# A change to a kernel

A Trainium2 kernel in raw Bass. Each change is traced through the code before it is run; then its result is given, and at the end why.

## The inputs

From the reference program:

~~~python
kernel_name = 'mk_flamingo_gated_d2_seqx_r4_b286a4'
~~~

The reference program's inputs, by name, type and shape:

~~~text
x: float32 [4, 1024, 256]
ctx_1024: float32 [4, 77, 256]
mask_BxS_ff1: float32 [4, 1024]
mask_BxS2_ik0: int32 [4, 77]
g_xattn: float32 [2]
g_ffn: float32 [2]
L0_xattn_Ws: float32 [256, 256]
L0_xattn_W: float32 [256, 256]
L0_xattn_w: float32 [256, 1]
L0_xattn_b: float32 [1, 256]
L0_xattn_Wcw: float32 [1, 256]
L0_xattn_bcw: float32 [1]
L0_xattn_Wcb: float32 [1, 256]
L0_xattn_bcb: float32 [1]
L0_ffn_W: float32 [256, 256]
L0_ffn_b: float32 [256]
L0_ffn_lora_down: float32 [4, 100]
L0_ffn_lora_up: float32 [50, 4]
L0_ffn_down_aux: float32 [100, 256]
L0_ffn_up_aux: float32 [256, 50]
L1_xattn_Wq: float32 [256, 256]
L1_xattn_bq: float32 [256]
L1_xattn_Wk: float32 [256, 256]
L1_xattn_bk: float32 [256]
L1_xattn_Wv: float32 [256, 256]
L1_xattn_bv: float32 [256]
L1_xattn_Wo: float32 [256, 256]
L1_xattn_bo: float32 [256]
L1_ffn_router_w: float32 [16, 256]
L1_ffn_bias: float32 [16]
L1_ffn_gate_w: float32 [16, 256, 256]
L1_ffn_up_w: float32 [16, 256, 256]
L1_ffn_down_w: float32 [16, 256, 256]
L1_ffn_sh_gate_w: float32 [256, 512]
L1_ffn_sh_up_w: float32 [256, 512]
L1_ffn_sh_down_w: float32 [512, 256]
~~~

## The kernel

This version passes the check below. Parts that the changes do not touch are left out, as marked.

~~~python
from contextlib import ExitStack
from dataclasses import dataclass
import numpy as np
import concourse.bass as bass
from concourse import mybir
F32 = mybir.dt.float32
F16 = mybir.dt.float16
I32 = mybir.dt.int32
ALU = mybir.AluOpType
ACT = mybir.ActivationFunctionType
AX = mybir.AxisListType.X
P = 128
D = 256
KC = D // P
B, S, TXT = 4, 1024, 77
TOK = 512
NT = TOK // P
STEPS = B * S // TOK
HALVES = S // TOK
# ... lines 20 to 23 left out
PCH = -(-PAIRS // P)
ROWS = [min(P, PAIRS - P * k) for k in range(PCH)]
GRP = -(-TXT // 4)
SL = 4 * GRP
E, NG, EPG, TOPG, TOPK = 16, 4, 4, 2, 4
EX = E + 2
# ... lines 30 to 32 left out
HRING = 8
SETS = 2 * GRP
SLOTS = 3 * EX
SOFT, FILM, KV, KVN, X1, LN2, LN2T, LIN, LN3, LN3T, QPROJ, PEAK, PEAKT, SCORES, PV, OT, WO, LN4, LN4T, ROUTE = (
    1, 4, 6, 5, 8, 9, 12, 14, 15, 18, 20, 22, 30, (31, 36), (35, 41), 42, 44, 45, 48, 50)
PEAK_SLOTS = [PEAK + u for u in range(NT * KC)]
SCORE_SLOTS = [first + k // 2 for first in SCORES for k in range(PCH)]
# ... lines 40 to 46 stand in the diff
BUSY1 = (2, 5, LN2T, PEAK, PEAK + 2, PEAK + 4, PEAK + 6, SCORES[0], SCORES[0] + 1, SCORES[0] + 2, SCORES[1] + 1)
TANH_SLOTS, TANH_SLOTS1 = ([i for i in range(1, SLOTS - 2) if i not in busy][:SETS] for busy in (BUSY, BUSY1))
KV0 = 20
class Tile:
    def __init__(self, t):
        self.t, self.half = t, t % HALVES
    def at(self, per, k):
        return self.t * per + k
    def batch_at(self, per, k):
        return self.t // HALVES * per + k
    def batch(self):
        return self.t // HALVES
GROUPS = STEPS // 2
CHUNKS = 2 * NT
BLOCKS = 48
NPAIR = BLOCKS // 2
ROWS_G = BLOCKS * P
WORDS = NPAIR
PLACE = 4
# ... lines 66 to 74 stand in the diff
    at: int
    routed: bool
    tile: int = 0
    e: int = 0
    f: int = 0
    g: int = 0
    pair: int = 0
    r: int = 0
    entries: tuple = ()
    y_ps: tuple = ()
# ... lines 85 to 115 stand in the diff
        entries += len(v.entries)
        v.y_before = y_used
        if v.routed or v.f:
# ... lines 119 to 130 left out
UNITS = plan()
START = {v.at: v for v in UNITS}
OF_R = {v.r: v for v in UNITS if v.routed}
OF_S = {(v.tile, v.e, v.f): v for v in UNITS if not v.routed}
ENTRIES = [(v, b) for v in UNITS for b in range(len(v.entries))]
# ... lines 136 to 139 left out
def entry_free(n):
    v, b = ENTRIES[n]
    return v.y_ps[b] if v.routed else v.y_ps[1]
# ... lines 143 to 155 left out
        self.eng, self.sem, self.n = eng, sem, 0
    def link(self, ins):
        ins.then_inc(self.sem, 1)
        self.n += 1
        self.eng.wait_ge(self.sem, self.n)
def build(nc, a, out):
    ctx = ExitStack()
    with ctx:
        ctx.enter_context(nc.allow_non_contiguous_dma(reason="small vectors and matrices, once"))
        def sb(name, shape, dt=F32):
            return ctx.enter_context(nc.sbuf_tensor(name, shape, dt))
        def sem(name):
            return ctx.enter_context(nc.semaphore(name))
        gate_hi, gate_lo, up_hi, up_lo = (sb(n, [P, EX, KC, D], F16) for n in
                                          ("gate_hi", "gate_lo", "up_hi", "up_lo"))
        down_dram = nc.dram_tensor("down_split", [EX, P, 2 * KC * D], F16, kind="Internal").ap()
# ... lines 172 to 178 stand in the diff
        RWh, RWl = sb("RWh", [P, KC, E], F16), sb("RWl", [P, KC, E], F16)
        ident = sb("ident", [P, P])
        head_mask = sb("head_mask", [P, HC, TXT], F16)
        pair_mask = sb("pair_mask", [P, PCH, HC, DH], F16)
        head_sel = sb("head_sel", [P, KC, HC, TXT], F16)
# ... lines 184 to 190 stand in the diff
        text_mask = sb("text_mask", [P, B, SL])
        ctxT_hi, ctxT_lo = sb("ctxT_hi", [P, KC, B * TXT], F16), sb("ctxT_lo", [P, KC, B * TXT], F16)
        gains = sb("gains", [P, 4])
# ... lines 194 to 196 left out
        bc_row = sb("bc_row", [P, 2])
# ... lines 198 to 205 stand in the diff
        stats, norm = sb("stats", [P, NT, 6]), sb("norm", [P, 2, NT])
# ... lines 207 to 210 left out
        qT_hi, qT_lo = sb("qT_hi", [P, KC, TOK], F16), sb("qT_lo", [P, KC, TOK], F16)
# ... lines 212 to 215 left out
        film = sb("film", [P, 2, NT])
# ... lines 217 to 223 stand in the diff
        before = sb("before", [P, P], F16)
        ones = sb("ones", [P, P], F16)
        iota = sb("iota", [P, BLOCKS])
        grank = sb("grank", [P, CHUNKS, E])
        gw = sb("gw", [P, CHUNKS, E])
        sel = sb("sel", [P, CHUNKS, E], F16)
        slot_i = sb("slot_i", [P, 2, CHUNKS, TOPK], I32)
        wk = sb("wk", [P, 2, CHUNKS, TOPK])
        ids = sb("ids", [1, 2, WORDS], I32)
        work = sb("work", [P, 7 * TOK])
        x_flat = x[:, :, :, :].rearrange("p h t d -> p (h t d)")
        Ws = x_flat[:, 0:512].rearrange("p (k d) -> p k d", k=KC)
        ctx_rows = x_flat[:, 512:1536].rearrange("p (b d) -> p b d", b=B)
# ... lines 237 to 254 left out
        half = PCH * TOK // 2
# ... lines 256 to 266 left out
        pick_w = xn_flat[:, TOPK * P:2 * TOPK * P].rearrange("p (k c e) -> p k c e", k=TOPK, c=CHUNKS)
        p0 = 2 * PAIRS
        over = work[:, p0:p0 + E * 8].rearrange("p (e j) -> p e j", e=E)
        lows = work[:, p0 + 128:p0 + 384].rearrange("p (e f) -> p e f", e=E)
        dest = work[:, p0 + 384:p0 + 512].rearrange("p (c e) -> p c e", c=CHUNKS)
# ... lines 272 to 282 stand in the diff
        down_tmp = [(hid_hi, hid_lo, n) for n in range(4)]
        psF = ctx.enter_context(nc.psum_tensor("psF", [P, 3, 512], F32))
# ... lines 285 to 290 left out
        xscan_loaded = sem("xscan_loaded")
        part_stored = [sem("part_stored0"), sem("part_stored1")]
        xc_loaded = [sem("xc_loaded0"), sem("xc_loaded1")]
        xc_stored = [sem("xc_stored0"), sem("xc_stored1")]
        gathered, added, final_stored = sem("gathered"), sem("added"), sem("final_stored")
        last_gathered = [sem(f"last_gathered{n}") for n in range(CHUNKS)]
        last_added = sem("last_added")
        xs_hi, xs_done = sem("xs_hi"), sem("xs_done")
# ... lines 299 to 304 stand in the diff
        text_loaded, wc_loaded, lora_loaded, rows_loaded = (
            sem(n) for n in ("text_loaded", "wc_loaded", "lora_loaded", "rows_loaded"))
# ... lines 307 to 310 left out
        setup_pe, setup_dve, setup_act, setup_chain, pool_chain = (
            sem(n) for n in ("setup_pe", "setup_dve", "setup_act", "setup_chain", "pool_chain"))
        ctx8_ready, kv_ps, kv_hi, kv_lo, kv_chain = (
            sem(n) for n in ("ctx8_ready", "kv_ps", "kv_hi", "kv_lo", "kv_chain"))
        xn_scan, xT_scan, hi_scan, lo_scan = (sem(n) for n in ("xn_scan", "xT_scan", "hi_scan", "lo_scan"))
        feat_ready = sem("feat_ready")
# ... lines 317 to 322 left out
        h_ready = sem("h_ready")
        rho_part = sem("rho_part")
# ... lines 325 to 334 left out
        wo_ps = sem("wo_ps")
# ... lines 336 to 341 left out
        y_ps, y_used = sem("y_ps"), sem("y_used")
        down_loaded = [sem(f"down_loaded{n}") for n in range(4)]
        xv = a["x"].rearrange("b (h t p) d -> (b h) p t d", h=HALVES, p=P)
# ... lines 345 to 355 left out
        def run(prelude, slot):
# ... lines 357 to 362 left out
            for i in range(FINAL):
                slot(i, LAST + 1, None, None)
        def place_due(i, s):
# ... lines 366 to 374 stand in the diff
            return (st, i - KV) if st.half == 0 and st.t else (None, 0)
        def kv_parts(n):
# ... lines 377 to 379 left out
            m, rows = n - 4, ROWS[n - 4]
# ... lines 381 to 384 left out
        def _(sp):
            def load_x(st):
                if st.t >= 2:
                    sp.wait_ge(part_stored[st.half], st.batch_at(16, 0))
# ... lines 389 to 398 stand in the diff
            sp.dma_start(wcol[:, :], a["L0_xattn_w"].rearrange("(k p) o -> p (k o)", p=P)).then_inc(text_loaded, 16)
            sp.dma_start(bcol[:, :], a["L0_xattn_b"].rearrange("o (k p) -> p (k o)", p=P)).then_inc(text_loaded, 16)
            smalls = ["L0_xattn_W", "L0_ffn_W", "L1_xattn_Wk", "L1_xattn_Wv", "L1_xattn_Wq", "L1_xattn_Wo"]
            for n, name in enumerate(smalls):
                dst = small_stage[n].rearrange("p (k d) -> p k d", k=KC)
                sp.dma_start(dst, w256(a[name])).then_inc(small_loaded[n], 16)
# ... lines 405 to 414 left out
            for n, name in enumerate(("g_xattn", "g_ffn")):
                sp.dma_start(gains[:, 2 * n:2 * n + 2], a[name].partition_broadcast(P)).then_inc(rows_loaded, 16)
            for dst, name in ((bq, "L1_xattn_bq"), (bk, "L1_xattn_bk")):
                sp.dma_start(dst[:, :], a[name].rearrange("(k p) -> p k", p=P)).then_inc(rows_loaded, 16)
            for dst, name in ((b1_row, "L0_ffn_b"), (bo_row, "L1_xattn_bo"), (bv_row, "L1_xattn_bv"), (rbias, "L1_ffn_bias")):
                sp.dma_start(dst[:, :], a[name].partition_broadcast(P)).then_inc(rows_loaded, 16)
# ... lines 421 to 424 left out
            for n in range(len(staged) + RING):
                if n >= RING:
                    sp.wait_ge(split_done, n - RING + 1)
                    e, what = staged[n - RING]
                    if what == "down":
                        src = down_tmp[e % 4]
# ... lines 431 to 439 left out
            for rows in xs_dram:
                sp.dma_start(rows.rearrange("(n p) c -> p n c", p=P // 2),
                             zeros.to_broadcast([P // 2, ROWS_G // (P // 2), 2 * D])).then_inc(zero_filled, 16)
            def slot(i, s, sc, st):
                T = s * SLOTS + i
                v = began(T, -6)
                if v and v.routed:
                    if v.pair == 0:
                        sp.wait_ge(scattered, 16 * CHUNKS * TOPK * (v.g + 1))
                    if v.r >= XGRING:
                        sp.wait_ge(up_ps, OF_R[v.r - XGRING].n + 1)
                    sp.dma_start_transpose(xg[:, v.r % XGRING], xs_dram[v.g % 2][v.pair * 2 * P:(v.pair + 1) * 2 * P, :]).then_inc(
                        xg_loaded[v.r % XGRING], 16)
                v = began(T, 3)
                if v and v.entries:
# ... lines 455 to 458 left out
                    for b, n in enumerate(v.entries):
                        if n >= 4:
                            sp.wait_ge(y_ps, entry_free(n - 4))
                        dst = down[:, n % 4].rearrange("p a b c -> p (a b c)")
                        if v.routed:
                            e = sp.snap((word >> (4 * b)) & 15, min_val=0, max_val=E - 1)
                            src = down_dram[bass.ds(e, 1)].rearrange("o p n -> (o p) n")
# ... lines 466 to 477 stand in the diff
                    sp.wait_ge(y_used, OF_S[done.t, EX - 1, 1].y_used[1])
# ... lines 479 to 492 stand in the diff
                    sp.dma_start(ov[2 * g + c // NT][:, c % NT], xc[:, n % 2]).then_inc(xc_stored[n % 2], 16)
            run(None, slot)
            for c in range(CHUNKS):
                sp.wait_ge(last_added, c + 1)
                sp.dma_start(ov[2 * GROUPS - 2 + c // NT][:, c % NT], x[:, c // NT, c % NT]).then_inc(final_stored, 16)
            for n in range(2):
                sp.wait_ge(xc_stored[n], 16 * ((GROUPS - 1) * CHUNKS // 2))
            sp.wait_ge(final_stored, 16 * CHUNKS)
        @block.gpsimd
        def _(pool):
# ... lines 503 to 515 left out
            pool.affine_select(out=head_mask[:, :, :], in_=head_mask[:, :, :], compare_op=ALU.is_ge, fill=0.0,
                               base=DH - 1, pattern=[[DH, HC], [0, TXT]], channel_multiplier=-1).then_inc(consts, 1)
# ... lines 518 to 520 left out
            pool.affine_select(out=pair_mask[:, :, :, :], in_=pair_mask[:, :, :, :], compare_op=ALU.is_ge, fill=0.0,
                               base=TXT - 1, pattern=[[-P, PCH], [TXT, HC], [0, DH]], channel_multiplier=-1).then_inc(consts, 1)
# ... lines 523 to 537 left out
            def slot(i, s, sc, st):
                T = s * SLOTS + i
# ... lines 540 to 546 left out
                if v:
                    n = v.n % 4
                    pool.wait_ge(ghi_done, v.n + 1)
                    if v.n >= 4:
                        pool.wait_ge(y_ps, hid_free(UNITS[v.n - 4]))
                    pool.tensor_tensor(hid_lo[:, n], tile[:, n], hid_hi[:, n], ALU.subtract).then_inc(glo_done, 1)
                if st and i == XS:
                    mine = xs[:, st.half]
                    pool.wait_ge(xn_ready, st.at(3, 3))
                    if st.t >= 2:
                        pool.wait_ge(scattered, 16 * CHUNKS * TOPK * (st.t // 2))
                    pool.tensor_copy(mine[:, :, 0:D], xn[:, :, :]).then_inc(xs_hi, 1)
# ... lines 559 to 565 stand in the diff
                        if g < 2:
                            pool.wait_ge(zero_filled, 32)
# ... lines 568 to 574 stand in the diff
                due = chunk_due(i, s, 0)
                if due:
                    g, c, n = due
# ... lines 578 to 589 stand in the diff
                    for n in range(2 * k0, min(2 * (k0 + 1), 9)):
                        pool.wait_ge(kv_hi, kst.batch_at(9, n + 1))
                        lo, hi, src = kv_parts(n)
                        pool.tensor_tensor(lo, src, hi, ALU.subtract).then_inc(kv_lo, 1)
                if st is None:
                    return
                for m in range(2 * PCH):
                    if i == SCORE_SLOTS[m]:
                        k, rows = m % PCH, ROWS[m % PCH]
                        pool.wait_ge(p_hi_ready, st.at(2 * PCH, m + 1))
                        pool.tensor_tensor(p_lo[0:rows, k], p32[0:rows, m % 2], p_hi[0:rows, k], ALU.subtract).then_inc(p_lo_ready, 1)
            run(None, slot)
            g = GROUPS - 1
            for m, count in enumerate(group_stored(g)):
                pool.wait_ge(y_stored[m], count)
            for c in range(CHUNKS):
                for k in range(TOPK):
                    pool.indirect_dma_start(last_rows[c][:, k], None, y_dram[g],
                                            bass.IndirectOffsetOnAxis(ap=slot_i[:, g % 2, c, k:k + 1], axis=0)).then_inc(last_gathered[c], 16)
        @block.tensor
        def _(pe):
            def product(out_, terms):
                for n, (lh, ll, rh, rl) in enumerate(terms):
# ... lines 613 to 616 left out
            def turn(out_, in_, rows=P):
                return pe.transpose(out_, in_, ident[0:rows, 0:rows])
# ... lines 619 to 660 left out
            owners = {}
# ... lines 662 to 677 left out
            def gate(v):
# ... lines 679 to 689 left out
                    pe.wait_ge(lo_ready, Tile(v.tile).at(8, 8))
# ... lines 691 to 697 stand in the diff
                    if v.y_before:
# ... lines 699 to 717 stand in the diff
                width = CHUNKS * E
                pe.matmul(psF[:, 1, 0:width], before[:, :], chosen, start=True, stop=False)
                for c in range(1, CHUNKS):
                    pe.matmul(psF[:, 1, c * E:width], ones[:, :], chosen[:, 0:width - c * E], start=False, stop=c == CHUNKS - 1)
# ... lines 722 to 731 stand in the diff
                pe.wait_ge(h_ready, st.at(2 * TXT, 8 * g + (c + 1) * len(js)))
# ... lines 733 to 736 left out
                last.then_inc(rho_part, 1)
            def prelude(j, st):
                if j == NORM1T:
                    pe.wait_ge(xn_scan, st.at(1, 1))
                    if st.t == 1:
# ... lines 742 to 748 stand in the diff
                    if st.t == 0:
# ... lines 750 to 766 left out
            def slot(i, s, sc, st):
                T = s * SLOTS + i
# ... lines 769 to 789 left out
                if kst and 0 <= k0 < KVN:
# ... lines 791 to 799 left out
                    for n in range(2 * k0, min(2 * (k0 + 1), 9)):
# ... lines 801 to 807 left out
                        else:
                            m = n - 4
                            rows = ROWS[m]
# ... lines 811 to 866 left out
                for m in range(2 * PCH):
                    if i == SCORE_SLOTS[m]:
# ... lines 869 to 875 left out
                        dst = psF[0:rows, k % 2]
# ... lines 877 to 882 left out
                if i in PV:
                    c = PV.index(i)
                    pe.wait_ge(p_lo_ready, st.at(2 * PCH, PCH * (c + 1)))
                    for t in range(NT):
                        cut, col = slice(t * P, (t + 1) * P), t % 2 * (P + HC)
                        for k in range(PCH):
                            rows = ROWS[k]
# ... lines 890 to 899 left out
                if i == WO:
                    pe.wait_ge(lo_ready, st.at(8, 6))
                    for t in range(NT):
# ... lines 903 to 905 left out
                        if t % 2:
                            last.then_inc(wo_ps, 1)
# ... lines 908 to 919 left out
        def _(act):
            def high_half(dst, ready, per, n, st, done, last=0):
                if on_dve(last, st):
                    return
                for c in range(KC):
                    act.wait_ge(ready, st.at(per, 2 * n + c + 1))
                    act.copy(dst[:, c], psF[:, c]).then_inc(done, 1)
            def prelude(j, st):
                if j == NORM1T:
                    high_half(xT_hi, xT_scan, 2, 0, st, hi_scan, last=2)
            def scan(i, st):
# ... lines 931 to 950 stand in the diff
                    scan(i, sc)
                v = began(T, 3)
                if v:
                    n = v.n % 4
                    act.wait_ge(g_done, v.n + 1)
                    if v.n >= 4:
                        act.wait_ge(y_ps, hid_free(UNITS[v.n - 4]))
# ... lines 958 to 961 left out
                if v:
# ... lines 963 to 972 left out
                    act.activation(tile[:, n], psG[:, v.n % 2], ACT.Tanh, scale=0.5).then_inc(tanh_done, 1)
# ... lines 974 to 996 left out
                for m in range(2 * PCH):
                    if i == SCORE_SLOTS[m]:
                        k, rows = m % PCH, ROWS[m % PCH]
# ... lines 1000 to 1015 left out
        def _(dve):
# ... lines 1017 to 1078 left out
            def split_expert(n):
                e, what = staged[n]
                dve.wait_ge(stage_loaded[n % RING], 16 * (n // RING + 1))
                if what == "down":
                    if e >= 4:
                        dve.wait_ge(down_stored[e % 4], 32 * (e // 4))
                    hi, lo, src = hid_hi[:, e % 4], hid_lo[:, e % 4], stage[n % RING]
                else:
                    hi, lo = (gate_hi, gate_lo) if what == "gate" else (up_hi, up_lo)
                    hi, lo, src = hi[:, e], lo[:, e], stage[n % RING].rearrange("p (k d) -> p k d", k=KC)
                split(su, hi, lo, src).then_inc(split_done, 1)
# ... lines 1090 to 1102 left out
            def inverse_root(ch, rstd):
                ch.link(dve.tensor_scalar(rstd.bitcast(I32), veps[:, :].bitcast(I32), -0.5, 1597463007.0,
                                          ALU.mult, ALU.add))
                for _ in range(3):
                    ch.link(dve.tensor_tensor(nwt[:, :], rstd, rstd, ALU.mult))
                    ch.link(dve.scalar_tensor_tensor(out=nwt[:, :], in0=nwt[:, :], scalar=-0.5, in1=veps[:, :],
# ... lines 1109 to 1118 stand in the diff
                for c in range(KC):
# ... lines 1120 to 1123 left out
                    dve.tensor_tensor(lo[:, c], psF[:, c], hi[:, c], ALU.subtract).then_inc(done, 1)
# ... lines 1125 to 1170 left out
            def choose(st):
# ... lines 1172 to 1174 left out
                dve.tensor_scalar(sel[:, mine], grank[:, mine], float(TOPK), None, ALU.is_lt).then_inc(sel_ready, 1)
# ... lines 1176 to 1183 left out
            def place(g):
# ... lines 1185 to 1187 left out
                dve.wait_ge(xs_done, 2 * g + 2)
# ... lines 1189 to 1199 left out
                                          past[0:1].unsqueeze(1).to_broadcast([1, BLOCKS, E]), ALU.is_ge))
                pl.link(dve.tensor_reduce(owner, fill, AX, ALU.add))
# ... lines 1202 to 1210 stand in the diff
                                         op0=ALU.mult, op1=ALU.add).then_inc(ids_ready, 1)
                dve.wait_ge(pos_read, g + 1)
                for k in range(TOPK):
                    dve.scalar_tensor_tensor(out=pick[:, k], in0=grank[:, :, :], scalar=float(k), in1=dest,
                                             op0=ALU.is_equal, op1=ALU.mult)
                    last = dve.scalar_tensor_tensor(out=pick_w[:, k], in0=grank[:, :, :], scalar=float(k), in1=gw[:, :, :],
                                                    op0=ALU.is_equal, op1=ALU.mult)
                pl.link(last)
                pl.link(dve.tensor_reduce(slot_f.rearrange("p c k -> p k c"), pick, AX, ALU.add))
                dve.tensor_copy(slot_i[:, n], slot_f).then_inc(slots_ready, 1)
                pl.link(dve.tensor_reduce(wk[:, n].rearrange("p c k -> p k c"), pick_w, AX, ALU.add))
            def add_shared(v, b):
                dve.wait_ge(y_ps, v.y_ps[b])
                if v.e > E:
                    dve.wait_ge(y_used, OF_S[v.tile, E, 1].y_used[b])
# ... lines 1226 to 1230 left out
            def keep_rows(v):
                dve.wait_ge(y_ps, v.y_ps[1])
                dve.tensor_copy(tile[:, v.n % 4].rearrange("p (b d) -> p b d", b=2), psY[:, :, :]).then_inc(y_used, 1)
            def add_rows(dst, rows, g, c):
                for k in range(TOPK):
                    last = dve.scalar_tensor_tensor(out=dst, in0=rows[:, k], scalar=wk[:, g % 2, c, k:k + 1], in1=dst,
                                                    op0=ALU.mult, op1=ALU.add)
                    if k < TOPK - 1:
                        ad.link(last)
                return last
            def prelude(j, st):
                if j == NORM1:
# ... lines 1243 to 1251 stand in the diff
                    low_half(xT_hi, xT_lo, hi_scan, 2, 0, st, lo_scan, turned=xT_scan, last=2)
# ... lines 1253 to 1263 stand in the diff
                        setup((0, 3, 6, 10).index(i) + 2)
                    for n in range(len(staged) * i // (SLOTS - 3), min(len(staged) * (i + 1) // (SLOTS - 3), len(staged))):
                        split_expert(n)
            def slot(i, s, sc, st):
                T = s * SLOTS + i
# ... lines 1269 to 1285 left out
                if st and i == 0:
                    dve.wait_ge(rho_part, st.at(SETS, SETS))
# ... lines 1288 to 1291 left out
                    choose(ex)
# ... lines 1293 to 1304 stand in the diff
                    prelude(phase, nx)
                kst, k0 = kv_stage(i, sc, st)
# ... lines 1307 to 1313 left out
                if kst and 0 <= k0 < KVN:
                    for n in range(2 * k0, min(2 * (k0 + 1), 9)):
# ... lines 1316 to 1324 left out
                        else:
                            m, rows = n - 4, ROWS[n - 4]
# ... lines 1327 to 1455 left out
~~~

## The check

Each version is built for the chip and then run in the instruction-level simulator with its race detector on. The run must end, and the outputs must be finite and agree with the reference within bounds. A version can fail by a data race, a semaphore race, a deadlock, NaN or inf, wrong values, a read of memory that it has not written, or a refusal by the build. The simulator fills memory that was never written with NaN and refuses most reads of bytes that still belong to an earlier tile.

## Change 1, to the kernel above

~~~diff
--- before.py
+++ after.py
@@ -40,7 +40,7 @@
 ROUTE_SLOTS = [ROUTE, ROUTE + 2, ROUTE + 3]
 CHOOSE = 3
 NORM1, NORM1T, FEAT, COPY = 0, 3, 5, 6
-PRELUDE = [48, 49, 51, 53, 53]
+PRELUDE = [27, 29, 51, 52, 53]
 PRELUDE0 = [42, 43, 45, 47, 53]
 PHASES = [NORM1, NORM1 + 1, NORM1T, FEAT, COPY]
 BUSY = (LN2T, LN3T, QPROJ, SCORES[0], SCORES[0] + 1, SCORES[0] + 2, SCORES[1], SCORES[1] + 1, OT, LN4T, PRELUDE[2])
@@ -66,9 +66,11 @@
 XS = 47
 SCATTER = 5
 XGRING = 3
-COMB = 5
+COMB = 6
+COMB_STEPS = (7, 8, 10)
+RESIDENT = 9
 LAST = STEPS + 2
-FINAL = 8
+FINAL = 15
 @dataclass
 class Unit:
     n: int
@@ -85,31 +87,41 @@
     y_used: tuple = ()
     y_before: int = 0
     stored: int = 0
+    resident: bool = False
 def plan():
     units = []
     nxt = [0] * GROUPS
-    def routed(s, u, g):
-        p = nxt[g]
-        nxt[g] += 1
-        units.append(Unit(len(units), s * SLOTS + 3 * u, True, g=g, pair=p, r=g * NPAIR + p))
-    for s in range(2, LAST + 1):
-        for u in range(6, 10):
-            if s - 2 < STEPS:
-                j = u - 6
-                units.append(Unit(len(units), s * SLOTS + 3 * u, False, tile=s - 2, e=E + j // 2, f=j % 2))
-        for u in range(18 if s == LAST else 16):
-            if 6 <= u < 10 and s < LAST:
-                continue
-            behind, now = (s - 5) // 2, (s - 3) // 2
-            g = now if s % 2 == 0 or u >= 10 else behind
-            if 0 <= g < GROUPS and nxt[g] < NPAIR and s >= 2 * g + 3:
-                routed(s, u, g)
+    def routed(s, us, g):
+        for u in us:
+            units.append(Unit(len(units), s * SLOTS + 3 * u, True, g=g, pair=nxt[g], r=g * NPAIR + nxt[g], resident=s >= RESIDENT))
+            nxt[g] += 1
+    def shared(s, u, t):
+        for j in range(4):
+            units.append(Unit(len(units), s * SLOTS + 3 * (u + j), False, tile=t, e=E + j // 2, f=j % 2, resident=s >= RESIDENT))
+    for s in range(2, STEPS):
+        shared(s, 6, s - 2)
+    shared(8, 10, 6)
+    shared(9, 0, 7)
+    routed(3, range(10, 16), 0)
+    routed(4, [*range(6), *range(10, 16)], 0)
+    routed(5, range(6), 0)
+    routed(5, range(10, 16), 1)
+    routed(6, [*range(6), *range(10, 16)], 1)
+    routed(7, range(6), 1)
+    routed(7, range(10, 14), 2)
+    routed(8, range(10), 2)
+    routed(9, range(4, 14), 2)
+    routed(9, range(14, 18), 3)
+    routed(10, range(18), 3)
+    routed(11, range(2), 3)
     units.sort(key=lambda v: v.at)
     entries = y_ps = y_used = 0
     stored = [0] * 4
     for n, v in enumerate(units):
         v.n = n
-        if v.routed:
+        if v.resident:
+            pass
+        elif v.routed:
             v.entries = (entries, entries + 1)
         elif v.f:
             v.entries = (entries,)
@@ -172,7 +184,9 @@
         xs_dram = [nc.dram_tensor(f"xs_rows{n}", [ROWS_G, 2 * D], F16, kind="Internal").ap() for n in range(2)]
         y_dram = [nc.dram_tensor(f"y_rows{n}", [ROWS_G, D], F32, kind="Internal").ap() for n in range(GROUPS)]
         x_part = nc.dram_tensor("x_part", [STEPS, P, NT * D], F32, kind="Internal").ap()
-        down = sb("down", [P, 4, 2, KC, D], F16)
+        big = sb("big", [P, E * D * KC])
+        big16 = big[:, :].bitcast(F16).rearrange("p (e a k d) -> p e a k d", e=E, a=2, k=KC)
+        down = big16[:, 0:4]
         W0h, W0l, W1h, W1l, Wqh, Wql, Wkh, Wkl, Wvh, Wvl, Woh, Wol = (
             sb(n, [P, KC, D], F16) for n in ("W0h", "W0l", "W1h", "W1l", "Wqh", "Wql",
                                              "Wkh", "Wkl", "Wvh", "Wvl", "Woh", "Wol"))
@@ -184,7 +198,6 @@
         lower = sb("lower", [P, E, E], F16)
         text_bias = sb("text_bias", [P, KC, B * TXT])
         scan_norm = sb("scan_norm", [P, 2, 2, NT])
-        text_now = sb("text_now", [P, KC, TXT])
         wcol = sb("wcol", [P, KC])
         wslide = sb("wslide", [P, KC, 63])
         coef_w, coef_b = sb("coef_w", [P, B, SL]), sb("coef_b", [P, B, SL])
@@ -198,8 +211,6 @@
         b1_row, bo_row, bv_row = sb("b1_row", [P, D]), sb("bo_row", [P, D]), sb("bv_row", [P, D])
         rbias = sb("rbias", [P, E])
         x = sb("x", [P, 2, NT, D])
-        xscan = sb("xscan", [P, NT, D])
-        feat = sb("feat", [P, KC, TOK])
         xn = sb("xn", [P, NT, D])
         xT_hi, xT_lo = sb("xT_hi", [P, KC, TOK], F16), sb("xT_lo", [P, KC, TOK], F16)
         eT_hi, eT_lo = sb("eT_hi", [P, KC, TOK], F16), sb("eT_lo", [P, KC, TOK], F16)
@@ -217,7 +228,9 @@
         sh_scale = sb("sh_scale", [P, 1])
         tile = sb("tile", [P, 4, TOK])
         hid_hi, hid_lo = sb("hid_hi", [P, 4, TOK], F16), sb("hid_lo", [P, 4, TOK], F16)
-        tanh_tiles = sb("tanh_tiles", [P, HRING, TOK])
+        tanh_tiles = big[:, 4 * TOK:12 * TOK].rearrange("p (n t) -> p n t", n=HRING)
+        feat = big[:, 12 * TOK:14 * TOK].rearrange("p (k t) -> p k t", k=KC)
+        xscan = big[:, 14 * TOK:16 * TOK].rearrange("p (t d) -> p t d", t=NT)
         xs = sb("xs", [P, 2, NT, 2 * D], F16)
         xg = sb("xg", [P, XGRING, 2 * KC, 2 * P], F16)
         xc = sb("xc", [P, 2, D])
@@ -272,11 +285,13 @@
         share, nblk, first, past = (work[:, p0 + 512 + E * n:p0 + 512 + E * (n + 1)] for n in range(4))
         slot_f = work[:, p0 + 576:p0 + 608].rearrange("p (c k) -> p c k", c=CHUNKS)
         owner = work[0:1, p0 + 608:p0 + 608 + BLOCKS]
-        last_rows = [tanh_tiles[:, 2 * n:2 * n + 2].rearrange("p a (k d) -> p (a k) d", k=2) for n in range(4)]
-        last_rows += [xn[:, :, :], xscan[:, :, :], feat[:, :, :].rearrange("p c (k d) -> p (c k) d", k=2),
-                      work[:, 0:NT * D].rearrange("p (k d) -> p k d", k=NT)]
+        last_rows = [big[:, 1024 * n:1024 * (n + 1)].rearrange("p (k d) -> p k d", k=TOPK) for n in range(CHUNKS)]
+        feat_rows = feat.rearrange("p c (k d) -> p (c k) d", k=2)
+        rows = [work[:, 1024 * n:1024 * (n + 1)].rearrange("p (k d) -> p k d", k=TOPK) for n in range(3)]
+        comb_rows = [[xscan], [xscan, feat_rows], [xn[:, :, :], *rows]]
+        down_last = [t[:, :, :].rearrange("p k (n d) -> p (k n) d", n=2).rearrange("p (a f) d -> p a f d", a=2) for t in (qT_hi, qT_lo)]
         stage = [tile[:, n, :] for n in range(4)]
-        stage += [down[:, n].rearrange("p a b c -> p (a b c)").bitcast(F32) for n in range(4)]
+        stage += [big[:, n * TOK:(n + 1) * TOK] for n in range(4)]
         small_stage = [xs[:, h, 2 * n:2 * n + 2].rearrange("p t d -> p (t d)").bitcast(F32) for h in range(2) for n in range(2)]
         small_stage += [t[:, :, :].rearrange("p k t -> p (k t)").bitcast(F32) for t in (eT_hi, eT_lo)]
         RING = len(stage)
@@ -299,6 +314,7 @@
         sel_ready, pos_ps, pos_read = sem("sel_ready"), sem("pos_ps"), sem("pos_read")
         slots_ready, ids_ready, scattered = sem("slots_ready"), sem("ids_ready"), sem("scattered")
         zero_filled = sem("zero_filled")
+        resident_loaded, last_loaded = sem("resident_loaded"), sem("last_loaded")
         xg_loaded = [sem(f"xg_loaded{n}") for n in range(XGRING)]
         y_stored = [sem(f"y_stored{n}") for n in range(4)]
         place_chain, add_chain = sem("place_chain"), sem("add_chain")
@@ -366,9 +382,14 @@
             g = (s - 3) // 2
             return g if i == PLACE and s % 2 and 0 <= g < GROUPS else None
         def chunk_due(i, s, lag):
-            g, c = (s - 6) // 2, (i - lag) // COMB
-            due = s % 2 == 0 and 0 <= g < GROUPS - 1 and i >= lag and (i - lag) % COMB == 0 and c < CHUNKS
-            return (g, c, g * CHUNKS + c) if due else None
+            T = s * SLOTS + i - lag
+            for g, first_step in enumerate(COMB_STEPS):
+                c, odd = divmod(T - first_step * SLOTS, COMB)
+                if not odd and 0 <= c < CHUNKS:
+                    return g, c, g * CHUNKS + c
+            return None
+        def rows_of(g, c):
+            return comb_rows[g][c % len(comb_rows[g])]
         def kv_stage(i, sc, st):
             if st is None:
                 return (sc, i - KV0) if sc and sc.t == 0 else (None, 0)
@@ -389,10 +410,8 @@
                 sp.dma_start(x[:, st.half], xv[st.t]).then_inc(x_loaded[st.half], 16)
             def load_scan(st):
                 if st.t:
-                    sp.wait_ge(xn_scan, st.at(1, 0))
-                if st.t == STEPS - 1:
-                    sp.wait_ge(added, CHUNKS)
-                sp.dma_start(xscan[:, :, :], xv[st.t]).then_inc(xscan_loaded, 16)
+                    sp.wait_ge(xT_scan, st.at(2, 0))
+                sp.dma_start(xscan, xv[st.t]).then_inc(xscan_loaded, 16)
             load_scan(Tile(0))
             sp.dma_start(ctx_rows[0:TXT], a["ctx_1024"].rearrange("b t d -> t b d")).then_inc(text_loaded, 16)
             sp.dma_start(Ws, w256(a["L0_xattn_Ws"])).then_inc(text_loaded, 16)
@@ -466,12 +485,28 @@
                         else:
                             src = down_dram[v.e]
                         sp.dma_start(dst, src).then_inc(down_loaded[n % 4], 16)
+                if s == RESIDENT - 1 and i == 2:
+                    sp.wait_ge(rho_part, STEPS * SETS)
+                    sp.dma_start(big16[:, 4:12].rearrange("p e a k d -> p e (a k d)"),
+                                 down_dram[4:12].rearrange("e p n -> p e n")).then_inc(resident_loaded, 16)
+                if s == RESIDENT - 1 and i == SLOTS - 3:
+                    sp.wait_ge(y_ps, entry_free(len(ENTRIES) - 1))
+                    sp.dma_start(big16[:, 0:4].rearrange("p e a k d -> p e (a k d)"),
+                                 down_dram[0:4].rearrange("e p n -> p e n")).then_inc(resident_loaded, 16)
+                if s == RESIDENT - 1 and i == SLOTS - 2:
+                    sp.wait_ge(wo_ps, 2 * STEPS)
+                    for n in range(2):
+                        sp.dma_start(down_last[n], down_dram[E + n].rearrange("p (a f d) -> p a f d", a=2, f=2)).then_inc(last_loaded, 16)
+                if s == RESIDENT and i == 0:
+                    sp.wait_ge(added, 2 * CHUNKS)
+                    sp.dma_start(big16[:, 12:16].rearrange("p e a k d -> p e (a k d)"),
+                                 down_dram[12:16].rearrange("e p n -> p e n")).then_inc(resident_loaded, 16)
                 v = began(T, 10)
                 if v and v.routed:
                     sp.wait_ge(y_used, v.y_used[0])
                     rows = y_dram[v.g][v.pair * 2 * P:(v.pair + 1) * 2 * P, :].rearrange("(b p) d -> p b d", p=P)
                     sp.dma_start(rows, tile[:, v.n % 4].rearrange("p (b d) -> p b d", b=2)).then_inc(y_stored[v.n % 4], 16)
-                if sc and 1 <= sc.t < STEPS - 1 and i == (44 if sc.t == STEPS - 2 else 3):
+                if sc and 1 <= sc.t < STEPS - 1 and i == 3:
                     load_scan(Tile(s + 1))
                 if 2 <= s < STEPS and i == 38:
                     done = Tile(s - 2)
@@ -479,14 +514,14 @@
                     sp.dma_start(x_part[done.t], x[:, done.half].rearrange("p t d -> p (t d)")).then_inc(part_stored[done.half], 16)
                 if 2 <= s < STEPS and i == 43:
                     load_x(Tile(s))
-                due = chunk_due(i, s, 0)
+                due = chunk_due(i, s, 2)
                 if due:
                     g, c, n = due
                     if n >= 2:
                         sp.wait_ge(xc_stored[n % 2], 16 * (n // 2))
                     t = 2 * g + c // NT
                     sp.dma_start(xc[:, n % 2], x_part[t, :, c % NT * D:(c % NT + 1) * D]).then_inc(xc_loaded[n % 2], 16)
-                due = chunk_due(i, s, COMB - 1)
+                due = chunk_due(i, s, COMB)
                 if due:
                     g, c, n = due
                     sp.wait_ge(added, n + 1)
@@ -559,7 +594,8 @@
                     pool.wait_ge(xs_hi, st.at(1, 1))
                     pool.tensor_tensor(mine[:, :, D:2 * D], xn[:, :, :], mine[:, :, 0:D], ALU.subtract).then_inc(xs_done, 1)
                 g = (s - 3) // 2
-                if s % 2 and 0 <= g < GROUPS and SCATTER <= i < SCATTER + 16:
+                width = 16 if g < GROUPS - 1 else 24
+                if s % 2 and 0 <= g < GROUPS and SCATTER <= i < SCATTER + width:
                     if i == SCATTER:
                         pool.wait_ge(xs_done, 2 * g + 2)
                         pool.wait_ge(slots_ready, g + 1)
@@ -568,7 +604,7 @@
                         else:
                             for v in [OF_R[(g - 1) * NPAIR - 1 - m] for m in range(XGRING)]:
                                 pool.wait_ge(xg_loaded[v.r % XGRING], 16 * (v.r // XGRING + 1))
-                    for n in range(2 * (i - SCATTER), 2 * (i - SCATTER) + 2):
+                    for n in range(32 * (i - SCATTER) // width, 32 * (i - SCATTER + 1) // width):
                         c, k = n // TOPK, n % TOPK
                         pool.indirect_dma_start(xs_dram[g % 2], bass.IndirectOffsetOnAxis(ap=slot_i[:, g % 2, c, k:k + 1], axis=0),
                                                 xs[:, c // NT, c % NT], None).then_inc(scattered, 16)
@@ -578,12 +614,10 @@
                     if c == 0:
                         for m, count in enumerate(group_stored(g)):
                             pool.wait_ge(y_stored[m], count)
-                        if s < STEPS:
-                            pool.wait_ge(xn_scan, s + 1)
-                    if n:
-                        pool.wait_ge(added, n)
+                    if c >= len(comb_rows[g]):
+                        pool.wait_ge(added, n + 1 - len(comb_rows[g]))
                     for k in range(TOPK):
-                        pool.indirect_dma_start(xscan[:, k], None, y_dram[g],
+                        pool.indirect_dma_start(rows_of(g, c)[:, k], None, y_dram[g],
                                                 bass.IndirectOffsetOnAxis(ap=slot_i[:, g % 2, c, k:k + 1], axis=0)).then_inc(gathered, 16)
                 kst, k0 = kv_stage(i, sc, st)
                 if kst and 0 <= k0 < KVN:
@@ -691,7 +725,6 @@
                 gate_up(v, psG, gate_hi, gate_lo).then_inc(gate_ps, 1)
             def up(v):
                 gate_up(v, psU, up_hi, up_lo).then_inc(up_ps, 1)
-                owners.pop(v.n, None)
             def down_part(v, b):
                 if b == 0:
                     pe.wait_ge(glo_done, v.n + 1)
@@ -699,19 +732,26 @@
                         pe.wait_ge(y_used, v.y_before)
                 elif not v.routed:
                     pe.wait_ge(y_used, v.y_used[0])
+                if v.routed and v.resident:
+                    pe.wait_ge(resident_loaded, 48)
+                    e = owners[v.n][b]
+                    wd = [[big16[:, bass.ds(e, 1), a, f].rearrange("p o d -> p (o d)") for f in range(2)] for a in range(2)]
+                elif v.resident:
+                    pe.wait_ge(last_loaded, 32)
+                    wd = [[down_last[v.e - E][:, a, f] for f in range(2)] for a in range(2)]
+                else:
+                    n = v.entries[b if v.routed else 0]
+                    pe.wait_ge(down_loaded[n % 4], 16 * (n // 4 + 1))
+                    wd = [[down[:, n % 4, a, f] for f in range(2)] for a in range(2)]
                 if v.routed:
-                    n = v.entries[b]
-                    pe.wait_ge(down_loaded[n % 4], 16 * (n // 4 + 1))
                     cut = [slice((2 * b + f) * P, (2 * b + f + 1) * P) for f in range(2)]
                     last = product(psY[:, b], [(hid_hi[:, v.n % 4, cut[f]], hid_lo[:, v.n % 4, cut[f]],
-                                                down[:, n % 4, 0, f], down[:, n % 4, 1, f]) for f in range(2)])
+                                                wd[0][f], wd[1][f]) for f in range(2)])
                 else:
-                    n = v.entries[0]
-                    pe.wait_ge(down_loaded[n % 4], 16 * (n // 4 + 1))
                     for t in (2 * b, 2 * b + 1):
                         cut = slice(t * P, (t + 1) * P)
                         last = product(psY[:, t % 2], [(hid_hi[:, (v.n - 1 + f) % 4, cut], hid_lo[:, (v.n - 1 + f) % 4, cut],
-                                                        down[:, n % 4, 0, f], down[:, n % 4, 1, f]) for f in range(2)])
+                                                        wd[0][f], wd[1][f]) for f in range(2)])
                 last.then_inc(y_ps, 1)
             def positions():
                 chosen = sel[:, :, :].rearrange("p c e -> p (c e)")
@@ -722,10 +762,10 @@
                 for c in range(CHUNKS):
                     last = pe.matmul(psF[:, 1, width:width + E], ones[:, :], sel[:, c], start=c == 0, stop=c == CHUNKS - 1)
                 return last
-            def transpose_x(done):
+            def transpose_x(done, src=xn):
                 for c in range(KC):
                     for t in range(NT):
-                        last = turn(psF[:, c, t * P:(t + 1) * P], xn[:, t, c * P:(c + 1) * P])
+                        last = turn(psF[:, c, t * P:(t + 1) * P], src[:, t, c * P:(c + 1) * P])
                     last.then_inc(done, 1)
             def rho_set(st, g, c):
                 js = range(min(4, TXT - 4 * g))
@@ -742,7 +782,7 @@
                         pe.wait_ge(kv_hi, 9)
                     if st.t >= 2:
                         pe.wait_ge(score_ready, st.at(1, -1))
-                    transpose_x(xT_scan)
+                    transpose_x(xT_scan, xscan)
                     if st.t == 0:
                         setup(0)
                 if j == FEAT:
@@ -931,20 +971,20 @@
                 for s in range(SETS):
                     if i == tanh_slots(st)[s]:
                         g, c = s // 2, s % 2
-                        if s == 0:
-                            act.wait_ge(feat_ready, st.at(2, 2))
-                            if st.t:
-                                act.wait_ge(rho_part, st.at(SETS, 0))
-                            if st.t == 0:
-                                act.wait_ge(rows_loaded, 128)
-                                act.activation(gains[:, :], gains[:, :], ACT.Tanh).then_inc(setup_act, 1)
+                        if s < 2:
+                            act.wait_ge(feat_ready, st.at(2, s + 1))
+                        if s == 0 and st.t:
+                            act.wait_ge(rho_part, st.at(SETS, 0))
+                        if s == 6 and st.t == 0:
+                            act.wait_ge(rows_loaded, 128)
+                            act.activation(gains[:, :], gains[:, :], ACT.Tanh).then_inc(setup_act, 1)
                         js = range(min(4, TXT - 4 * g))
                         if s >= 2:
                             act.wait_ge(rho_part, st.at(SETS, s - 1))
                         for j in js:
                             n = 8 * g + c * len(js) + j
                             act.activation(tanh_tiles[:, n % HRING], feat[:, c], ACT.Tanh,
-                                           bias=text_now[:, c, 4 * g + j:4 * g + j + 1]).then_inc(h_ready, 1)
+                                           bias=text_bias[:, c, st.batch() * TXT + 4 * g + j:st.batch() * TXT + 4 * g + j + 1]).then_inc(h_ready, 1)
             def slot(i, s, sc, st):
                 T = s * SLOTS + i
                 if sc:
@@ -1109,10 +1149,10 @@
                                                      op0=ALU.mult, op1=ALU.mult))
                     ch.link(dve.scalar_tensor_tensor(out=rstd, in0=nwt[:, :], scalar=1.5, in1=rstd,
                                                      op0=ALU.add, op1=ALU.mult))
-            def normalise(ch, src, norm, done):
+            def normalise(ch, src, norm, done, dst=xn):
                 inverse_root(ch, norm[:, 1])
                 for t in range(NT):
-                    last = dve.tensor_scalar(xn[:, t, :], src[:, t, :], norm[:, 0, t:t + 1], norm[:, 1, t:t + 1],
+                    last = dve.tensor_scalar(dst[:, t, :], src[:, t, :], norm[:, 0, t:t + 1], norm[:, 1, t:t + 1],
                                              ALU.subtract, ALU.mult)
                 last.then_inc(done, 1)
             def low_half(hi, lo, ready, per, n, st, done, turned=xT_ps, last=0):
@@ -1202,9 +1242,8 @@
                 pl.link(dve.tensor_scalar(owner, owner, float(E - 1), None, ALU.min))
                 if g >= 2:
                     dve.wait_ge(up_ps, OF_R[(g - 1) * NPAIR - 1].n + 1)
-                    for v in [OF_R[(g - 1) * NPAIR - 1]]:
-                        for m in v.entries:
-                            dve.wait_ge(down_loaded[m % 4], 16 * (m // 4 + 1))
+                    for m in OF_R[(g - 1) * NPAIR - 1].entries:
+                        dve.wait_ge(down_loaded[m % 4], 16 * (m // 4 + 1))
                     dve.wait_ge(gathered, 16 * TOPK * CHUNKS * (g - 1))
                 two = owner.rearrange("p (w b) -> p w b", b=2)
                 dve.scalar_tensor_tensor(out=ids[0:1, n], in0=two[:, :, 1], scalar=float(E), in1=two[:, :, 0],
@@ -1243,9 +1282,7 @@
                     dve.wait_ge(xscan_loaded, st.at(16, 16))
                     moments(sn, xscan, scan_norm[:, st.half])
                 if j == NORM1 + 1:
-                    if st.t >= 2:
-                        dve.wait_ge(xs_done, st.t - 1)
-                    normalise(sn, xscan, scan_norm[:, st.half], xn_scan)
+                    normalise(sn, xscan, scan_norm[:, st.half], xn_scan, dst=xscan)
                     if st.t == 0:
                         setup(0)
                 if j == NORM1T:
@@ -1253,11 +1290,11 @@
                     if st.t == 0:
                         setup(1)
                 if j == COPY:
-                    if st.t:
-                        dve.wait_ge(h_ready, st.at(2 * TXT, 0))
                     dve.wait_ge(feat_ps, st.at(1, 1))
-                    dve.tensor_copy(feat[:, :, :], psF[:, 0:KC]).then_inc(feat_ready, 1)
-                    dve.tensor_copy(text_now[:, :, :], text_bias[:, :, bass.ds(st.batch() * TXT, TXT)]).then_inc(feat_ready, 1)
+                    for c in range(KC):
+                        if st.t:
+                            dve.wait_ge(h_ready, st.at(2 * TXT, c - 1))
+                        dve.tensor_copy(feat[:, c], psF[:, c]).then_inc(feat_ready, 1)
             def scan(i, st):
                 if st.t == 0:
                     if i in (0, 3, 6, 10):
@@ -1293,12 +1330,12 @@
                 g = place_due(i, s)
                 if g is not None:
                     place(g)
-                due = chunk_due(i, s, COMB - 2)
+                due = chunk_due(i, s, COMB - 1)
                 if due:
                     g, c, n = due
                     dve.wait_ge(gathered, 16 * TOPK * (n + 1))
                     dve.wait_ge(xc_loaded[n % 2], 16 * (n // 2 + 1))
-                    add_rows(xc[:, n % 2], xscan, g, c).then_inc(added, 1)
+                    add_rows(xc[:, n % 2], rows_of(g, c), g, c).then_inc(added, 1)
                 if sc:
                     scan(i, sc)
                 for phase, nx in preludes(i, sc):
~~~

### Trace

1. Hunks in order.
 - PRELUDE slots 27, 29, 51, 52, 53.
 - COMB 6, COMB_STEPS, RESIDENT, FINAL; `resident` and an explicit plan.
 - `big` replaces `down`; text_now, xscan and feat allocations go; tanh_tiles, feat and xscan become views of `big`.
 - last_rows, comb_rows, down_last, stage views; semaphores resident_loaded and last_loaded.
 - chunk_due and rows_of.
 - load_scan waits xT_scan; resident loads on SP; chunk lags 2 and COMB.
 - Scatter width 24 for the last group.
 - Gather: xn_scan wait removed, `added` wait altered, destination rows_of.
 - PE: owners kept, down_part operands, transpose from xscan.
 - ACT: feat_ready per chunk, gains tanh moved, bias from text_bias.
 - DVE: normalise in place, COPY per chunk, add at lag 5.

2. Constants. SLOTS = 3*18 = 54, GRP = 20, SETS = 40, STEPS = 8, GROUPS = 4, CHUNKS = 8. `big` is 16*256*2 = 8192 fp32, 32768 bytes per partition. Removed: down 8192, tanh 16384, feat 4096, xscan 4096, text_now 616 bytes, total 33384. Space shrinks.

3. Layout. down is fp32 words 0..2047, tanh 2048..6143, feat 6144..7167, xscan 7168..8191. In experts these are 0..3, 4..11, 12..13, 14..15. The views are disjoint, and stage (words 0..2047) touches only down. Shapes: feat_rows and xscan are [P,4,256]; down_last turns [P,2,512] into [P,4,256], then [P,2,2,256]. Legal.

4. Plan counts. Group 0: 6+12+6 = 24. Group 1: 6+12+6 = 24. Group 2: 4+10+10 = 24. Group 3: 4+18+2 = 24. Shared tiles 0..5 run in steps 2..7, tile 6 at step 8 u=10..13, tile 7 at step 9 u=0..3. No u is used twice. The group 3 scatter occupies slots 5..28 of step 9; its first unit is at slot 42, with the xg load 6 slots earlier at 36. No circular order appears.

5. Resident loads. Experts 4..11 wait `rho_part` >= 320, all PE reads of tanh tiles. Experts 0..3 wait for the last streamed entry's y_ps. Experts 12..15 wait `added` >= 16, the final adds out of xscan and feat_rows; the same SP queue already waited for rho_part 320, so feat is free. down_last waits wo_ps 16, which follows the last query reads. PE waits for all 48 and all 32 increments. Closed.

6. Scan pipeline. load_scan for tile 7 is at step 6 slot 3 and waits xT_scan >= 14, tile 6's transposes complete. Tile 7's moments come at step 6 slot 27, in-place normalise at slot 29 (its waits chain through the links), and PE transposes xscan at slot 51 after xn_scan >= 8. Closed among SP, DVE and PE.

7. feat and tanh. DVE writes feat[:, 0] of the next tile after h_ready 154t - 1 and feat[:, 1] after 154t. The last set g = 19, c = 1 has one j (77 = 4*19+1), so the last count is chunk 1 and the one before it is chunk 0. ACT waits feat_ready 2t+1 and 2t+2 for sets 0 and 1. Bias index runs to batch*77+76. Closed.

8. Combine schedule. Group 0: Pool gathers at step 7 slots 0, 6, ..., 42, DVE adds 5 slots later, SP stores 6 slots later. xc loads sit at lag 2 and wait for the previous store of that buffer. At g = 0, len(comb_rows[0]) = 1, so c = 1 waits added >= 1, c = 7 waits added >= 7. Ordered inside the group.

9. Does the first gather of group 0 (c = 0, T = 378) follow tile 7's last use of xscan? Its waits are only `y_stored[m]` for group 0. Condition `c >= len(comb_rows[g])` is 0 >= 1, false. The removed line was `pool.wait_ge(xn_scan, s + 1)`. Group 0's last unit is step 5 u=5, so y_stored says nothing of step 6 slot 51. Pool's earlier printed waits are xn_ready at XS = 47 for tile 5 and ghi_done for units up to slot 45. ACT produces hid_hi at lag 3, near slot 48, from work queued ahead of the transposes at 51. PE reads xscan through `turn(psF..., src...)` with no printed line making Pool wait for xT_scan >= 16. The gather is a DMA writing those bytes, and issue slots are no order between engines; the Trainium skill's overview says the engines run in parallel and synchronise only through semaphores. Pool's lines 540 to 546 are left out, but Pool's own wait on ghi_done depends on that earlier work.

10. Does group 1's first gather (step 8 slot 0, c = 0, n = 8) follow group 0's last add? rows_of(0, 7) = xscan and rows_of(1, 0) = xscan. DVE adds chunk 7 at step 7 slot 42+5 = 47, raising added to 8. Pool tests 0 >= 2, false, so no added wait; formerly `if n:` gave added >= 8. Pool last waited for added >= 7 at slot 42. Group 1's y_stored ends with step 7 u=5, slot 15. The last step 7 unit begins at slot 39, and the next at step 8 slot 0 reaches Pool only later. The XS wait at slot 47 takes xn_ready of tile 6, incremented for LN4 at slot 46, before the add at 47. So DVE's four reads of xscan and the new gather's write are unordered by the printed lines. By the printed lines alone this second gap stands too.

11. Group 1 c = 1 into feat_rows also carries no added wait; feat's last ACT reads precede ACT's work for the step 8 units, which may cover it. Group 2 uses xn and three work ranges at step 10; work ends at word 3072 of 3584. Chunks 4 onward wait added, and the attention writers finished in step 8. No firmer fault there.

12. Deadlock and values. SP at step 9 slot 0 waits added 16, reached at step 8 slot 47 by engines that need nothing from SP issued after it. The final gathers cover all of `big` after group 3's y_stored, hence after all resident reads. Dataflow is right when timing is kind.

13. Weighing. By the printed lines, two accesses to xscan lack an order: the gather at step 7 slot 0 against PE's transposes, and the gather at step 8 slot 0 against DVE's last add. The first is met first. With the race detector on, a data race is the forecast; the remaining doubt is an unseen Pool wait.

Verdict before the run: it fails with a data race (chance of passing: 22 in 100).

### Result

The version deadlocked.

~~~text
DeadlockException: Deadlock detected!
simulate(): machine quiescent with 17 timeline(s) still parked — deadlock:
  core 0 I-1346: parked on SemWait { wait: SyncWait { sync_type: semaphore, id: 111, ant_name: Some("added"), wait_mode: sem_ge_imm, wait_value: Some(1), wait_reg: None }, receive_overhead_ns: 0 }
  core 0 I-15546: parked on SemWait { wait: SyncWait { sync_type: semaphore, id: 170, ant_name: Some("ctx8_ready"), wait_mode: sem_ge_imm, wait_value: Some(4), wait_reg: None }, receive_overhead_ns: 12 }
  core 0 I-2712: parked on SemWait { wait: SyncWait { sync_type: semaphore, id: 127, ant_name: Some("slots_ready"), wait_mode: sem_ge_imm, wait_value: Some(3), wait_reg: None }, receive_overhead_ns: 8 }
  core 0 I-29332: parked on SemWait { wait: SyncWait { sync_type: semaphore, id: 221, ant_name: Some("g_done"), wait_mode: sem_ge_imm, wait_value: Some(64), wait_reg: None }, receive_overhead_ns: 4 }
  core 0 I-33284: parked on SemWait { wait: SyncWait { sync_type: semaphore, id: 110, ant_name: Some("gathered"), wait_mode: sem_ge_imm, wait_value: Some(512), wait_reg: None }, receive_overhead_ns: 7 }
[cut]
~~~

## Trying a fix

The run parks on `gathered` >= 512. In `place(2)`, step 7 slot 4, the vector engine waits for 16*4*8*1 = 512, all eight gathers of group 0. `COMB_STEPS` now starts these only at step 7 slot 0; chunk 1 needs `added` >= 1, which the same engine raises at slot 5. Pool stands at slot 5 on `slots_ready` >= 3, and `added` >= 1 is likely the store on SP. The list is cut. The wait protects `slot_i`, still wanted with `wk` by group 0, so an index per group is needed; moving the combine back would meet tile 7 in `xscan`. Steps 9 to 11 suspect missing orders for `xscan` and `feat_rows`. Also, overlapping chunks share the count `gathered`: a later chunk's increments can fill an earlier wait, so the altered `added` condition is itself at fault.

~~~diff
--- before.py
+++ after.py
@@ -241,6 +241,6 @@
         gw = sb("gw", [P, CHUNKS, E])
         sel = sb("sel", [P, CHUNKS, E], F16)
-        slot_i = sb("slot_i", [P, 2, CHUNKS, TOPK], I32)
-        wk = sb("wk", [P, 2, CHUNKS, TOPK])
+        slot_i = sb("slot_i", [P, GROUPS, CHUNKS, TOPK], I32)
+        wk = sb("wk", [P, GROUPS, CHUNKS, TOPK])
         ids = sb("ids", [1, 2, WORDS], I32)
         work = sb("work", [P, 7 * TOK])
@@ -607,5 +607,5 @@
                     for n in range(32 * (i - SCATTER) // width, 32 * (i - SCATTER + 1) // width):
                         c, k = n // TOPK, n % TOPK
-                        pool.indirect_dma_start(xs_dram[g % 2], bass.IndirectOffsetOnAxis(ap=slot_i[:, g % 2, c, k:k + 1], axis=0),
+                        pool.indirect_dma_start(xs_dram[g % 2], bass.IndirectOffsetOnAxis(ap=slot_i[:, g, c, k:k + 1], axis=0),
                                                 xs[:, c // NT, c % NT], None).then_inc(scattered, 16)
                 due = chunk_due(i, s, 0)
@@ -615,9 +615,13 @@
                         for m, count in enumerate(group_stored(g)):
                             pool.wait_ge(y_stored[m], count)
-                    if c >= len(comb_rows[g]):
-                        pool.wait_ge(added, n + 1 - len(comb_rows[g]))
+                    if n:
+                        pool.wait_ge(added, n)
+                    else:
+                        pool.wait_ge(xT_scan, 2 * STEPS)
+                    if n == CHUNKS + 1:
+                        pool.wait_ge(rho_part, STEPS * SETS)
                     for k in range(TOPK):
                         pool.indirect_dma_start(rows_of(g, c)[:, k], None, y_dram[g],
-                                                bass.IndirectOffsetOnAxis(ap=slot_i[:, g % 2, c, k:k + 1], axis=0)).then_inc(gathered, 16)
+                                                bass.IndirectOffsetOnAxis(ap=slot_i[:, g, c, k:k + 1], axis=0)).then_inc(gathered, 16)
                 kst, k0 = kv_stage(i, sc, st)
                 if kst and 0 <= k0 < KVN:
@@ -640,5 +644,5 @@
                 for k in range(TOPK):
                     pool.indirect_dma_start(last_rows[c][:, k], None, y_dram[g],
-                                            bass.IndirectOffsetOnAxis(ap=slot_i[:, g % 2, c, k:k + 1], axis=0)).then_inc(last_gathered[c], 16)
+                                            bass.IndirectOffsetOnAxis(ap=slot_i[:, g, c, k:k + 1], axis=0)).then_inc(last_gathered[c], 16)
         @block.tensor
         def _(pe):
@@ -1245,5 +1249,4 @@
                     for m in OF_R[(g - 1) * NPAIR - 1].entries:
                         dve.wait_ge(down_loaded[m % 4], 16 * (m // 4 + 1))
-                    dve.wait_ge(gathered, 16 * TOPK * CHUNKS * (g - 1))
                 two = owner.rearrange("p (w b) -> p w b", b=2)
                 dve.scalar_tensor_tensor(out=ids[0:1, n], in0=two[:, :, 1], scalar=float(E), in1=two[:, :, 0],
@@ -1257,6 +1260,6 @@
                 pl.link(last)
                 pl.link(dve.tensor_reduce(slot_f.rearrange("p c k -> p k c"), pick, AX, ALU.add))
-                dve.tensor_copy(slot_i[:, n], slot_f).then_inc(slots_ready, 1)
-                pl.link(dve.tensor_reduce(wk[:, n].rearrange("p c k -> p k c"), pick_w, AX, ALU.add))
+                dve.tensor_copy(slot_i[:, g], slot_f).then_inc(slots_ready, 1)
+                pl.link(dve.tensor_reduce(wk[:, g].rearrange("p c k -> p k c"), pick_w, AX, ALU.add))
             def add_shared(v, b):
                 dve.wait_ge(y_ps, v.y_ps[b])
@@ -1273,5 +1276,5 @@
             def add_rows(dst, rows, g, c):
                 for k in range(TOPK):
-                    last = dve.scalar_tensor_tensor(out=dst, in0=rows[:, k], scalar=wk[:, g % 2, c, k:k + 1], in1=dst,
+                    last = dve.scalar_tensor_tensor(out=dst, in0=rows[:, k], scalar=wk[:, g, c, k:k + 1], in1=dst,
                                                     op0=ALU.mult, op1=ALU.add)
                     if k < TOPK - 1:
~~~

Each group owns its `slot_i` and `wk`, so `place(2)` writes nothing that group 0 still uses and needs no gather. The two tensors grow by 512 bytes per partition together, against 616 freed. Pool's new waits name events of earlier slots, which should close no circle. The risk is a fault in steps 8 to 11, never reached before, or a left-out line that reads `slot_i` or `owners` another way. A pass is somewhat likelier than not. Chance of passing: 60 in 100.

The patched version passed the check.

The run, made in the simulator and not on a chip, confirms that the cycle ends once `place(2)` no longer waits for `gathered`, which an index and weights per group allow. The "eight gathers" are eight chunks of four DMAs. `added` >= n also orders more than the row buffers need: it gives up the lookahead of one to three chunks in groups 1 and 2. A semaphore per row buffer would keep it, with Pool's increments and the counts in DVE's `gathered` waits changed to match, and each gather still waiting for the last add out of its buffer. The `xT_scan` and `rho_part` waits were not tested alone.

## Why change 1 failed

The rule comes from the code: a wait cannot be met by work queued behind it, or by work that needs what the waiting engine gives later. Before the change group 0's gathers stood in step 6, a step ahead of `place(2)`.

`wk` needs a copy per group too, since `place(2)` would overwrite group 0's weights before its adds.

For the shared count `gathered`, the Trainium skill's DMA page says that two DMAs in flight on one semaphore can meet a wait early. A chip would hang as well (not run).

The trace in hindsight. Step 12 went wrong. "Dataflow is right when timing is kind" and its deadlock check covered only SP's `added` wait at step 9. Step 8 listed the gathers and the adds 5 slots later, yet no step set them against `place(2)` at step 7, slot 4. Its `gathered` wait stands as context in the hunk that edits `place`; computing 512 against the 64 issued would have shown the hang. Step 4's "No circular order appears" weighed only scatters against units. The reuse of `slot_i[:, g % 2]` and `wk` by groups 0 and 2 was never checked either.

Steps 9 and 10 named races on `xscan`. The run that deadlocked reported none, and the patched version adds waits at both places, so the runs do not confirm them. Step 13 forecast the wrong failure: a possible race, and not the hang on every schedule. Nor did a step ask whether chunks in flight together could share the count `gathered`.

To carry over. When a change moves a stage, recompute every wait on that stage's semaphores, unedited context lines included, and check that the increments can be issued without anything that the waiting engine, or a queue that it holds up, does only after the wait.
